# A change to a kernel

A Trainium2 kernel in raw Bass. Each change is traced through the code before it is run; then its result is given, and at the end why.

## The inputs

The reference program's inputs, by name, type and shape:

~~~text
L0_attn_a_x: float32 [4, 1024, 128]
L0_attn_a_wq: float32 [128, 128]
L0_attn_a_aq: float32 [16, 128]
L0_attn_a_bq: float32 [128, 16]
L0_attn_a_wk: float32 [128, 128]
L0_attn_a_ak: float32 [16, 128]
L0_attn_a_bk: float32 [128, 16]
L0_attn_a_wv: float32 [128, 128]
L0_attn_a_av: float32 [16, 128]
L0_attn_a_bv: float32 [128, 16]
L0_attn_a_wo: float32 [128, 128]
L0_attn_a_ao: float32 [16, 128]
L0_attn_a_bo: float32 [128, 16]
L0_attn_b_Wq: float32 [128, 128]
L0_attn_b_bq: float32 [128]
L0_attn_b_Wkd: float32 [128, 64]
L0_attn_b_bkd: float32 [64]
L0_attn_b_Wku: float32 [32, 256]
L0_attn_b_bku: float32 [256]
L0_attn_b_Wo: float32 [128, 128]
L0_attn_b_bo: float32 [128]
L0_ffn_router_w: float32 [8, 128]
L0_ffn_w1: float32 [8, 512, 128]
L0_ffn_w2: float32 [8, 128, 512]
~~~

## The kernel

This version passes the check below. Parts that the changes do not touch are left out, as marked.

~~~python
from contextlib import ExitStack
import concourse.bass as bass
from concourse import mybir
ALU = mybir.AluOpType
ACT = mybir.ActivationFunctionType
AX = mybir.AxisListType
F32 = mybir.dt.float32
BF16 = mybir.dt.bfloat16
U32 = mybir.dt.uint32
I32 = mybir.dt.int32
P = 128
D = 128
B = 4
S = 1024
NT = B * S
TILES = NT // P
# ... lines 17 to 19 left out
NEG = -1e30
HG = 4
ROWG = 2
SLOTS = HG // ROWG
GROUPS = B * (H // HG)
QB = S // P
CH = 512
PARTS = 3
VW = 32
# ... lines 29 to 32 left out
MROW = SROWS
# ... lines 34 to 38 left out
STEP = 8
# ... lines 40 to 46 left out
LOW_KEYS_LAST = UNITS.index((1, 3))
PBUF = 4
LAG = 2
def unit_cols(u):
    c, j = UNITS[u]
    q0 = max(P * j, CH * c)
    return q0, CH * (c + 1) - q0
WAYS = 6
BY_DIAGONAL, BY_PAST = 3, 4
POSITIONS = (0, 2, 1, 3)
def max_steps():
    steps = []
    for half in range(2):
# ... lines 60 to 63 left out
        steps += [("diagonal", half, None, s) for s in range(SLOTS)]
    return steps
STEPS = max_steps()
BANKS = ROWG * len(STEPS)
LOW_STEPS = sum(half == 0 for _, half, _, _ in STEPS)
LOW_BANKS = ROWG * LOW_STEPS
RING = 3
# ... lines 71 to 89 left out
        for what in body.split():
# ... lines 91 to 110 left out
    what, x, y = item
# ... lines 112 to 120 left out
def use_at(what, x, last):
    return uses(last).index((what, x))
# ... lines 123 to 125 left out
class Norm:
    def __init__(self, nc, ctx, tag, x, xn, xnT, ident):
        sb = lambda n, s: ctx.enter_context(nc.sbuf_tensor(f"{tag}_{n}", s, F32))
        sem = lambda n: ctx.enter_context(nc.semaphore(f"{tag}_{n}"))
        self.nc, self.x, self.xn, self.xnT, self.ident = nc, x, xn, xnT, ident
# ... lines 131 to 135 left out
        self.bank = [ctx.enter_context(nc.psum_tensor(f"{tag}_xT{i}", [P, CH], F32)) for i in range(2)]
# ... lines 137 to 139 left out
    def normalise(self, dve, c, between=lambda i: None):
        nc, tiles = self.nc, range(4 * c, 4 * c + 4)
        for t in tiles:
            nc.vector.bn_stats(self.stats[:, t, :], self.x[:, t, :]).then_inc(self.steps, 1)
        dve.wait_ge(self.steps, NORM_STEPS * c + 4)
        for t in tiles:
# ... lines 146 to 148 left out
        nc.vector.tensor_scalar(v, self.mv[:, 4 * c:4 * c + 4, 1], EPS, None, ALU.add).then_inc(self.steps, 1)
# ... lines 150 to 154 left out
        nc.vector.tensor_scalar(y.bitcast(I32), self.bits[:], -1.0, float(0x5F3759DF), ALU.mult,
                                ALU.add).then_inc(self.steps, 1)
        for i in range(NEWTON):
# ... lines 158 to 167 left out
            nc.vector.scalar_tensor_tensor(out=y, in0=w, scalar=1.5, in1=y, op0=ALU.add,
# ... lines 169 to 172 left out
    def scale(self, engine, c, tiles, done):
        for t in (4 * c + i for i in tiles):
# ... lines 175 to 182 left out
    def turn(self, pe, c):
# ... lines 184 to 187 left out
        for i in range(4):
            last = nc.tensor.transpose(self.bank[c % 2][:, i * P:(i + 1) * P], self.xn[:, 4 * c + i, :], self.ident[:])
        last.then_inc(self.turned, 1)
    def copy(self, act, c):
        act.wait_ge(self.turned, c + 1)
        self.nc.scalar.activation(self.xnT[:, c * CH:(c + 1) * CH], self.bank[c % 2][:], ACT.Copy).then_inc(self.copied, 1)
class Adder:
    def __init__(self, nc, ctx, tag, x, gate, y_dram, buffers):
        self.buffers = buffers
        sem = lambda n: ctx.enter_context(nc.semaphore(f"{tag}_{n}"))
# ... lines 198 to 215 left out
    def add_first(self, pool, c):
        pool.wait_ge(self.scaled, 4 * (c + 1))
        tiles = self.x[:, 4 * c:4 * c + 4, :]
        self.nc.gpsimd.tensor_tensor(tiles, tiles, self.y[c % self.buffers][:, 0, :, :], ALU.add).then_inc(self.first_added, 1)
    def add_second(self, dve, c, i):
# ... lines 221 to 223 left out
        self.nc.vector.scalar_tensor_tensor(out=self.x[:, t, :], in0=self.y[c % self.buffers][:, 1, i, :],
                                            scalar=self.gate[:, 1, t:t + 1], in1=self.x[:, t, :], op0=ALU.mult,
                                            op1=ALU.add).then_inc(self.added, 1)
def places(products, side, slot_of):
    runs = []
    for row, parts in enumerate(products):
# ... lines 230 to 239 left out
def load_group(nc, sp, k, loaded, g, par, half):
    for large, q, kk, n in ((True, "qL", "kL", LROWS), (False, "qS", "kS", SROWS)):
        for r in range(ROWG):
            rows = slice(64 * r, 64 * r + n)
            cols = slice(half * CH, (half + 1) * CH)
            for dst, dram in ((k[q][par][rows, half, :, :], k[q + "_dram"]), (k[kk][par][rows, :, cols], k[kk + "_dram"])):
                sp.dma_start(dst, bass.AP(dram.tensor, (g * HG + r) * n * S + half * CH,
                                          [[S, n], [ROWG * n * S, SLOTS], [1, CH]])).then_inc(loaded[half][par], 16)
def project(nc, tag, x, xn, xnT, ident, x_in, results, v_sb, k, loaded, wq, wk,
            wv, bq, bk, bv, latent, spent):
    N = NT // CH
    with ExitStack() as ctx:
        sb = lambda n, s, d: ctx.enter_context(nc.sbuf_tensor(f"{tag}_{n}", s, d))
        sem = lambda n: ctx.enter_context(nc.semaphore(f"{tag}_{n}"))
        ps = lambda n: [ctx.enter_context(nc.psum_tensor(f"{tag}_{n}{i}", [P, CH], F32)) for i in range(2)]
        qk_bank, v_bank, l_bank = ps("qk"), ps("v"), ps("l")
        parts = [sb(f"parts{i}", [P, PARTS, CH], BF16) for i in range(4)]
        rest = [sb(f"rest{i}", [P, CH], F32) for i in range(2)]
        gl = [sb(f"gl{i}", [64, CH], F32) for i in range(2)] if latent else None
        norm = Norm(nc, ctx, tag, x, xn, xnT, ident)
# ... lines 260 to 268 left out
        def by_head_group(c):
            seq, half = divmod(c, S // CH)
# ... lines 271 to 274 left out
        def _(pe):
            norm.turn(pe, 0)
            for c in range(N):
                pe.wait_ge(norm.copied, c + 1)
                src = xnT[:, c * CH:(c + 1) * CH]
# ... lines 280 to 298 left out
                for k in range(4):
                    left = gl[c % 2][:, k * P:(k + 1) * P] if latent else xnT[:, c * CH + k * P:c * CH + (k + 1) * P]
# ... lines 301 to 340 left out
        def _(dve):
# ... lines 342 to 356 left out
            for c in range(N):
                if c + 1 < N:
                    normalise(c + 1)
                for s in range(2):
# ... lines 361 to 365 left out
                    nc.vector.scalar_tensor_tensor(out=rest[n % 2][:], in0=qk_bank[n % 2][:],
                                                   scalar=0.0 if b is None else b, in1=parts[n % 4][:, SLOT_OF[s](0), :],
                                                   op0=ALU.add, op1=ALU.subtract).then_inc(rest_done, 1)
                if bv is not None:
                    dve.wait_ge(v_ready, c + 1)
                    dst, src = by_head_group(c)
                    by_group = bv[:].rearrange("p (g w) -> p g w", w=HG * HD).unsqueeze(1)
                    nc.vector.tensor_tensor(dst, src, by_group.broadcast_to([P, 4, H // HG, HG * HD]),
                                            ALU.add).then_inc(v_copied, 1)
# ... lines 375 to 390 left out
        def _(sp):
            for c in range(adder.buffers if adder else 0):
                adder.load(sp, c)
            for c in range(N):
# ... lines 395 to 402 left out
                seq, half = divmod(c, S // CH)
                cols = slice(half * CH, (half + 1) * CH)
                for s, names in enumerate((("qL", "qS"), ("kL", "kS"))):
                    sp.wait_ge(third_done, 2 * c + s + 1)
                    for name, runs in zip(names, PLACES[s]):
                        for row, slot, n in runs:
                            sp.dma_start(k[name + "_dram"][seq, :, row:row + n, cols],
# ... lines 410 to 413 left out
class Results:
    def __init__(self, nc, ctx, tag, k):
        sem = lambda n: ctx.enter_context(nc.semaphore(f"{tag}_{n}"))
# ... lines 417 to 422 left out
    def store(self, sp, oT, g, c):
        sp.wait_ge(self.o_copied, 2 * g + c + 1)
        dst = bass.AP(self.o_dram.tensor, g * (P * S) + c * CH, [[S, P], [1, CH]])
        sp.dma_start(dst, oT[:]).then_inc(self.stored, 16)
    def fetch_sums(self, sp, b):
        sp.wait_ge(self.stored, 16 * 2 * (H // HG) * (b + 1))
        src = bass.AP(self.o_dram.tensor, (b * H * VW + HD) * S, [[VW * S, H], [P, S // P], [1, P]])
        sp.dma_start(self.sums[:, b, :], src).then_inc(self.sums_in, 16)
    def invert(self, dve, first, end):
        dve.wait_ge(self.sums_in, 16 * end)
        self.nc.vector.reciprocal(self.inverse[:, first:end, :], self.sums[:, first:end, :]).then_inc(self.inverted, end - first)
    def put_inverse(self, sp, b):
        sp.wait_ge(self.inverted, b + 1)
        sp.dma_start(bass.AP(self.r_dram.tensor, b * H * S, [[P, P], [1, P]]), self.inverse[:, b, :]
                     ).then_inc(self.inverse_out, 16)
    def fetch_rows(self, sp, b):
        sp.dma_start(self.cT[:, b * S:(b + 1) * S], bass.AP(self.o_dram.tensor, b * H * VW * S, [[VW * S, H], [S, HD], [1, S]])
                     ).then_inc(self.rows_in, 16)
    def fetch_inverse(self, sp, b, put):
        sp.wait_ge(self.inverse_out, 16 * put)
        sp.dma_start(self.spread[:, b * S:(b + 1) * S], bass.AP(self.r_dram.tensor, b * H * S, [[S, H], [0, HD], [1, S]])
                     ).then_inc(self.rows_in, 16)
    def scale(self, eng, engine, n):
        eng.wait_ge(self.rows_in, 32 * (B - 1 if n < 2 * (B - 1) else B))
        cols = slice(n * CH, (n + 1) * CH)
        engine.tensor_tensor(self.cT[:, cols], self.cT[:, cols], self.spread[:, cols], ALU.mult).then_inc(self.scaled, 1)
def attention(nc, tag, v_sb, results, k, loaded, later, later_in, spent):
    SCALE = float(HD) ** -0.5
    MPARTS = ROWG * PARTS * SLOTS * 4
    NM = ROWG * 16
    with ExitStack() as ctx:
        sb = lambda n, s, d: ctx.enter_context(nc.sbuf_tensor(f"{tag}_{n}", s, d))
        ps = lambda n, s: ctx.enter_context(nc.psum_tensor(f"{tag}_{n}", s, F32))
        sem = lambda n: ctx.enter_context(nc.semaphore(f"{tag}_{n}"))
        qL, qS, kL, kS, v = k["qL"], k["qS"], k["kL"], k["kS"], k["v"]
        prob = [sb(f"prob{i}", [P, HG, CH], F32) for i in range(PBUF)]
        ways = [sb(f"ways{i}", [P, ROWG, SLOTS, 4, WAYS], F32) for i in range(2)]
        mx = [sb(f"mx{i}", [P, ROWG, SLOTS * 4], F32) for i in range(2)]
# ... lines 461 to 466 stand in the diff
        ring = [ps(f"ring{i}", [P, CH]) for i in range(RING)]
        pv = ps("pv", [P, CH])
        lo_loaded, hi_loaded = loaded
        v_set = sem("v_set")
        ring_ready, ring_free = sem("ring_ready"), sem("ring_free")
        joined, chain, cut_done = sem("joined"), sem("chain"), sem("cut_done")
        ways_set, m_loaded = sem("ways_set"), sem("m_loaded")
        st_ready, st_free, sel_done, pv_done = sem("st_ready"), sem("st_free"), sem("sel_done"), sem("pv_done")
        o_copied = results.o_copied
        block = ctx.enter_context(nc.Block())
        def groups(eng, body):
            body(0, 0, 0, True, False)
            with eng.Fori(0, GROUPS // 2 - 1) as i:
                body(2 * i + 1, i, 1, False, False)
                body(2 * i + 2, i + 1, 0, False, False)
            body(GROUPS - 1, GROUPS // 2 - 1, 1, False, True)
        @block.sync
        def _(sp):
            def send(par, half):
                n = PARTS * SLOTS * 4
                for r in range(ROWG):
                    dst = qS[par][64 * r + MROW:64 * r + MROW + PARTS, half, :, :]
                    sp.dma_start(dst.rearrange("a s (i q) -> a (s i) q", q=P),
                                 mrow[half][n * r:n * (r + 1), :]).then_inc(m_loaded, 16)
            def load(g, par, half):
                load_group(nc, sp, k, loaded, g, par, half)
            load(1, 1, 0)
            load(1, 1, 1)
            sp.wait_ge(st_free, 1)
            send(0, 0)
            for dst, src in later:
                sp.dma_start(dst, src).then_inc(later_in, 16)
            def step(g, par, first, last, half_done=lambda: None):
# ... lines 500 to 534 left out
        def _(pool):
            for s in spent:
                nc.gpsimd.sem_clear(s)
            spent[:] = [v_set, ring_ready, ring_free, joined, chain, cut_done, ways_set, m_loaded, st_ready, st_free,
# ... lines 539 to 542 left out
            def cut_max(n, half):
                parts = cut[half]
                pool.wait_ge(joined, n + 1)
                nc.gpsimd.tensor_tensor(parts[:, :, 0, :], mx[half][:], zero[:], ALU.add).then_inc(chain, 1)
# ... lines 547 to 549 left out
                nc.gpsimd.tensor_tensor(parts[:, :, 1, :], rest[:], zero[:], ALU.add).then_inc(chain, 1)
                pool.wait_ge(chain, 3 * n + 3)
                nc.gpsimd.tensor_tensor(parts[:, :, 2, :], rest[:], parts[:, :, 1, :], ALU.subtract).then_inc(cut_done, 1)
            fill = pool.alloc_register(f"{tag}_fill")
            pool.reg_mov(fill, 0)
# ... lines 555 to 558 left out
            def body(g, nth, par, first, last):
                base = use_base(g)
                for u, (c, j) in enumerate(UNITS):
# ... lines 562 to 568 left out
                    if j >= 4 * c:
                        pool.wait_ge(st_free, base + use_at("scores", (u, SLOTS - 1), last) + 1)
                        pool.reg_mul(fill, fill, 2)
                        diag = prob[u % PBUF][:, :, 0:P]
                        nc.gpsimd.affine_select(out=diag, in_=diag, compare_op=ALU.is_ge, fill=fill, base=0,
                                                pattern=[[0, HG], [1, P]], channel_multiplier=-1
# ... lines 575 to 577 left out
        def _(act):
            def copy_out(g, c, first):
                act.wait_ge(pv_done, NU * g + LAST[c] + 1)
                if not first:
                    act.wait_ge(results.stored, 16 * (2 * g + (1 if c else -1)))
                nc.scalar.activation(oT[c][:], pv[:], ACT.Copy).then_inc(o_copied, 1)
            def copy_max(n, half, at, bank):
                act.wait_ge(st_ready, at + 1)
                if not (isinstance(n, int) and n < 2):
                    act.wait_ge(m_loaded, NM * (n - 1))
                nc.scalar.activation(mrow[half][:], st[bank][0:MPARTS, 0, 0:P], ACT.Copy).then_inc(st_free, 1)
            copy_max(0, 0, 0, 0)
            def body(g, nth, par, first, last):
                base, at, odd = use_base(g), 0, use_base(0) % 2
                for u in range(NU):
                    _, n = unit_cols(u)
                    if not (first and u < PBUF):
                        act.wait_ge(pv_done, NU * g + u - PBUF + 1)
                    for what, x, y in ORDER[u]:
                        if skipped((what, x, y), first, last):
                            continue
                        bank = (odd + at) % 2
                        if what == "scores":
                            act.wait_ge(st_ready, base + at + 1)
                            nc.scalar.activation(prob[u % PBUF][:, ROWG * x:ROWG * (x + 1), 0:n], st[bank][:, :, 0:n],
                                                 ACT.Exp, scale=SCALE).then_inc(st_free, 1)
                        elif what == "turn":
                            copy_max(2 * (g + y) + x, x, base + at, bank)
                        elif what == "copy":
                            copy_out(g - y, x, first and x == 0)
                        at += what in USES
                if last:
                    copy_out(g, 1, False)
            groups(act, body)
        @block.tensor
        def _(pe):
            def maxima(par, step, at, bank):
# ... lines 615 to 624 stand in the diff
                if what == "past":
                    for r in range(ROWG):
                        free(r)
                        nc.tensor.matmul(out[r][:], q[rows[r], half, s, i * P:(i + 1) * P], kk[rows[r], s, 0:CH],
                                         start=True, stop=True).then_inc(ring_ready, 1)
                elif what == "across":
                    for t in range(SLOTS):
                        for r in range(ROWG):
                            if t == 0:
                                free(r)
                            mm = nc.tensor.matmul(out[r][:, 256 * t:256 * (t + 1)], q[rows[r], half, t, 2 * P:3 * P],
                                                  kk[rows[r], t, first:first + 2 * P], start=True, stop=True)
                            if t == SLOTS - 1:
                                mm.then_inc(ring_ready, 1)
                elif what == "below":
                    for r in range(ROWG):
                        free(r)
                        nc.tensor.matmul(out[r][:, 0:P], q[rows[r], half, s, P:2 * P], kk[rows[r], s, first:first + P],
                                         start=True, stop=True)
                    for r in range(ROWG):
                        nc.tensor.matmul(out[r][:, P:CH], q[rows[r], half, s, 3 * P:4 * P],
# ... lines 646 to 664 stand in the diff
                if not (isinstance(at, int) and at < 2):
                    pe.wait_ge(st_free, at - 1)
            def turn_max(n, half, at, bank):
                st_wait(at)
                pe.wait_ge(cut_done, n + 1)
                nc.tensor.matmul(st[bank][0:MPARTS, 0, 0:P], cut[half][:].rearrange("p r a x -> p (r a x)"),
                                 k["ident_bf"][:], start=True, stop=True).then_inc(st_ready, 1)
            def scores(par, u, s, at, bank):
                c, j = UNITS[u]
                q0, n = unit_cols(u)
                keys, queries = slice(j * P, (j + 1) * P), slice(q0 - c * CH, q0 - c * CH + n)
                st_wait(at)
                for r in range(ROWG):
                    rows = slice(64 * r, 64 * r + LROWS)
                    nc.tensor.matmul(st[bank][:, r, 0:n], kL[par][rows, s, keys], qL[par][rows, c, s, queries],
                                     start=True, stop=False, skip_group_check=True)
                for r in range(ROWG):
                    rows = slice(64 * r, 64 * r + AROWS)
                    last = nc.tensor.matmul(st[bank][:, r, 0:n], kS[par][rows, s, keys], qS[par][rows, c, s, queries],
                                            start=False, stop=True, skip_group_check=True)
                last.then_inc(st_ready, 1)
            def product(g, par, w, back, first, last):
                c, j = UNITS[w]
                q0, n = unit_cols(w)
                off = q0 - c * CH
                if w == 0:
                    pe.wait_ge(v_set, g + 1)
                if w in (0, LAST[0] + 1) and not (first and w == 0):
                    pe.wait_ge(o_copied, 2 * g + (w > 0))
                if j >= 4 * c:
                    d = sum(jj >= 4 * cc for cc, jj in UNITS[:w + 1])
                    pe.wait_ge(sel_done, NDIAG * g + d)
                else:
                    pe.wait_ge(st_free, use_base(g) + use_at("scores", (w, SLOTS - 1), last and not back) + 1)
                for h in range(HG):
                    made = nc.tensor.matmul(pv[VW * h:VW * (h + 1), off:off + n], v[par][:, j, h, :],
                                            prob[w % PBUF][:, h, 0:n], start=(j == 0), stop=True,
                                            skip_group_check=True)
                made.then_inc(pv_done, 1)
            pe.wait_ge(lo_loaded[0], NL)
            pe.wait_ge(hi_loaded[0], NL)
            for step in range(len(STEPS)):
                maxima(0, step, ROWG * step, ROWG * step % RING)
                if step == LOW_STEPS + 3:
                    turn_max(0, 0, 0, 0)
            def body(g, nth, par, first, last):
                base, at, odd = use_base(g), 0, use_base(0) % 2
                for u, (c, j) in enumerate(UNITS):
                    if u == 0:
                        pe.wait_ge(m_loaded, NM * (2 * g + 1))
                        if not last:
                            pe.wait_ge(lo_loaded[1 - par], NL * (nth + par + 1))
                    if u == LAST[0] + 1:
                        pe.wait_ge(m_loaded, NM * (2 * g + 2))
                    for what, x, y in ORDER[u]:
                        if skipped((what, x, y), first, last):
                            continue
                        bank = (odd + at) % 2
                        if what == "scores":
                            scores(par, u, x, base + at, bank)
                        elif what == "maxima":
                            if x == LOW_STEPS:
                                pe.wait_ge(hi_loaded[1 - par], NL * (nth + par + 1))
                            maxima(1 - par, x, BANKS * (g + 1) + ROWG * x, ROWG * x % RING)
                        elif what == "product":
                            back = u < LAG
                            if not (first and back):
                                product(g - back, (1 - par) if back else par, x, back, first, last)
                        elif what == "turn":
                            turn_max(2 * (g + y) + x, x, base + at, bank)
                        at += what in USES
                if last:
                    for w in range(NU - LAG, NU):
                        product(g, par, w, False, first, last)
            groups(pe, body)
        @block.vector
        def _(dve):
# ... lines 742 to 760 stand in the diff
                out = mx[half][:].rearrange("p r (s b a) -> p (r s) a b", s=SLOTS, a=2)
                partial = ways[half][:].rearrange("p r s (a b) w -> p (r s) a b w", a=2)
                nc.vector.tensor_reduce(out, partial, AX.X, ALU.max).then_inc(joined, 1)
            for half in range(2):
                nc.vector.memset(ways[half][:], -3e38).then_inc(ways_set, 1)
            dve.wait_ge(ways_set, 2)
            for n in range(BANKS):
                row_max(n, n, n % RING)
                if n == LOW_BANKS - 1:
                    join_max(0, LOW_BANKS)
            join_max(1, BANKS)
            def body(g, nth, par, first, last):
                for u in range(NU):
                    for what, x, y in ORDER[u]:
                        if what == "maxima" and not last:
                            for n in range(ROWG * x, ROWG * (x + 1)):
                                row_max(n, BANKS * (g + 1) + n, n % RING)
                                if n == LOW_BANKS - 1:
                                    join_max(0, BANKS * (g + 1) + LOW_BANKS)
                                elif n == BANKS - 1:
                                    join_max(1, BANKS * (g + 2))
                if last:
                    results.invert(dve, 0, B - 1)
                    for n in range(2 * (B - 1)):
                        results.scale(dve, nc.vector, n)
            groups(dve, body)
def close_attention(nc, tag, results, x, xn, xnT, xn_dram, wo, bo, router, top, at, ident):
    N = TILES // 4
    with ExitStack() as ctx:
        sem = lambda n: ctx.enter_context(nc.semaphore(f"{tag}_{n}"))
        ps = lambda n: [ctx.enter_context(nc.psum_tensor(f"{tag}_{n}{i}", [P, CH], F32)) for i in range(2)]
        o_bank = ps("o")
        logit_bank = [ctx.enter_context(nc.psum_tensor(f"{tag}_logits{i}", [P, 4, E_N], F32)) for i in range(2)]
        logits = ctx.enter_context(nc.sbuf_tensor(f"{tag}_logits", [P, TILES, E_N], F32))
        norm = Norm(nc, ctx, tag, x, xn, xnT, ident)
        made, added, biased = sem("made"), sem("added"), sem("biased")
# ... lines 797 to 801 left out
        def _(pe):
            for n in range(N + 2):
                if n < N:
# ... lines 805 to 811 left out
                    last.then_inc(made, 1)
# ... lines 813 to 829 left out
        def _(pool):
            for n in range(N + 1):
                if bo is not None and n < N:
                    for t in range(4 * n, 4 * n + 4):
                        nc.gpsimd.tensor_tensor(x[:, t, :], x[:, t, :], bo[:], ALU.add).then_inc(biased, 1)
# ... lines 835 to 840 left out
        def _(dve):
            def top_of(c, i):
# ... lines 843 to 849 left out
                elif i < 9:
                    t = 4 * c + i - 5
                    dve.wait_ge(tops, t + 1)
                    nc.vector.max_index(at[:, t, :], top[:, t, :], logits[:, t, :]).then_inc(at_done, 1)
            for n in range(N + LAGGING):
                if n < N:
                    dve.wait_ge(made, n + 1)
# ... lines 857 to 859 left out
                    nc.vector.tensor_tensor(xs, o_bank[n % 2][:].rearrange("p (i d) -> p i d", d=D), xs,
                                            ALU.add).then_inc(added, 1)
# ... lines 862 to 879 left out
def route(nc, tag, top, at, k, gate, take, give, tile_expert):
    with ExitStack() as ctx:
        sb = lambda n, s, d=F32: ctx.enter_context(nc.sbuf_tensor(f"{tag}_{n}", s, d))
        ps = lambda n, s: ctx.enter_context(nc.psum_tensor(f"{tag}_{n}", s, F32))
        sem = lambda n: ctx.enter_context(nc.semaphore(f"{tag}_{n}"))
        before = ps("before", [P, E_N, PAIRS])
# ... lines 886 to 915 left out
        def times_tile(engine, m):
            tiles = k["count_up_bf"][:, STEP * m:STEP * (m + 1)].unsqueeze(1)
            engine.tensor_tensor(hot_id[m % NB][:, 1, :, :], tile_hot[m % NB][:],
                                 tiles.broadcast_to([P, XTILES, STEP]), ALU.mult).then_inc(tile_id[m % 2], 1)
        @block.tensor
        def _(pe):
            pe.wait_ge(hot_done, 1)
            nc.tensor.matmul(before[:], k["earlier"][:], hot[:], start=True, stop=True).then_inc(counted, 1)
            nc.tensor.matmul(total[:], k["all_ones"][:], hot[:], start=True, stop=True).then_inc(counted, 1)
# ... lines 925 to 950 left out
        def _(dve):
            nc.vector.tensor_tensor(den[:], top[:, :, 1], top[:, :, 0], ALU.subtract).then_inc(small, 1)
            nc.vector.tensor_copy(atf[:].rearrange("p k t -> p t k"), at[:, :, 0:2]).then_inc(small, 1)
            dve.wait_ge(small, 2)
            nc.vector.tensor_tensor(hot[:], atf[:].rearrange("p k t -> p (k t)").unsqueeze(1).broadcast_to([P, E_N, PAIRS]),
                                    k["count_up"][:, 0:E_N].unsqueeze(2).broadcast_to([P, E_N, PAIRS]),
                                    ALU.is_equal).then_inc(hot_done, 1)
            dve.wait_ge(exp_done, 1)
            nc.vector.tensor_scalar(den[:], gate[:, 1, :], 1.0, None, ALU.add).then_inc(small, 1)
# ... lines 960 to 965 left out
            nc.vector.tensor_tensor_scan(flat(run), k["ones_row"][:], flat(total), 0.0, ALU.mult,
                                         ALU.add).then_inc(small, 1)
# ... lines 968 to 970 left out
            nc.vector.tensor_tensor(pos[:], run[:], before[:], ALU.add).then_inc(small, 1)
            nc.vector.tensor_reduce(count[:], total[:], AX.X, ALU.add).then_inc(small, 1)
            dve.wait_ge(small, 9)
            nc.vector.tensor_tensor(more[:], count[:].unsqueeze(2).broadcast_to([P, E_N, TILES]),
                                    k["by_tile"][:].unsqueeze(1).broadcast_to([P, E_N, TILES]),
                                    ALU.is_gt).then_inc(small, 1)
            dve.wait_ge(small, 10)
            nc.vector.tensor_reduce(ntile[:], more[:], AX.X, ALU.add).then_inc(small, 1)
            dve.wait_ge(small, 11)
            nc.vector.tensor_tensor_scan(end[:], k["ones_row"][:, 0:E_N], ntile[:], 0.0, ALU.mult,
                                         ALU.add).then_inc(small, 1)
# ... lines 982 to 987 left out
            nc.vector.tensor_tensor(pos[:], pos[:], shift[:].unsqueeze(2).broadcast_to([P, E_N, PAIRS]),
                                    ALU.add).then_inc(small, 1)
# ... lines 990 to 992 left out
            nc.vector.tensor_reduce(slots[:], sel[:].rearrange("p e n -> p n e"), AX.X, ALU.add).then_inc(small, 1)
# ... lines 994 to 1002 left out
            for m in range(PAIRS // STEP):
                if m >= NB:
                    dve.wait_ge(mixed, m - NB + 1)
                for width, dst, place, done in ((XTILES, tile_hot, slot_tile, tiles_hot), (P, row_hot, slot_row, rows_hot)):
                    here = place[:, STEP * m:STEP * (m + 1)].unsqueeze(1)
                    nc.vector.tensor_tensor(dst[m % NB][:], k["count_steps"][:, 0:width, :],
                                            here.broadcast_to([P, width, STEP]), ALU.is_equal).then_inc(done, 1)
# ... lines 1010 to 1012 left out
            nc.vector.tensor_tensor(past[:], k["count_up"][0:1, 0:XTILES].unsqueeze(2).broadcast_to([1, XTILES, E_N]),
                                    end[0:1, :].unsqueeze(1).broadcast_to([1, XTILES, E_N]),
                                    ALU.is_ge).then_inc(small, 1)
            dve.wait_ge(small, 21)
            nc.vector.tensor_reduce(texp[:], past[:], AX.X, ALU.add).then_inc(small, 1)
# ... lines 1018 to 1022 left out
            nc.vector.tensor_tensor(inverse[:], wrap[:], inverse_parts[:, 0, :], ALU.add).then_inc(small, 1)
# ... lines 1024 to 1026 left out
            nc.vector.tensor_scalar(pair0[:], inverse[:], -1.0, 0.0, ALU.add, ALU.max).then_inc(small, 1)
            dve.wait_ge(small, 27)
            nc.vector.scalar_tensor_tensor(out=give[:], in0=inverse[:], scalar=-1.0, in1=spare[:], op0=ALU.add,
                                           op1=ALU.add).then_inc(small, 1)
            nc.vector.tensor_scalar(wrap[:], pair0[:], float(NT), float(NT), ALU.is_ge, ALU.mult).then_inc(small, 1)
            dve.wait_ge(small, 29)
            nc.vector.tensor_tensor(take[:], pair0[:], wrap[:], ALU.subtract).then_inc(small, 1)
def experts(nc, tag, xn_dram, y_dram, take, give, tile_expert, w1, w2, ident, gathered, put, turn_no):
# ... lines 1035 to 1037 left out
    with ExitStack() as ctx:
        sb = lambda n, s, d=F32: ctx.enter_context(nc.sbuf_tensor(f"{tag}_{n}", s, d))
        sem = lambda n: ctx.enter_context(nc.semaphore(f"{tag}_{n}"))
        ps = lambda n: [ctx.enter_context(nc.psum_tensor(f"{tag}_{n}{i}", [P, CH], F32)) for i in range(2)]
# ... lines 1042 to 1069 left out
        def _(pe):
            def turn(j, r):
# ... lines 1072 to 1075 left out
                nc.tensor.transpose(t_bank[r % 2][:, 0:P], xg[r][:], ident[:]).then_inc(turned, 1)
# ... lines 1077 to 1149 left out
def close(nc, x, gate, y_dram, out):
    N = TILES // 4
    with ExitStack() as ctx:
        adder = Adder(nc, ctx, "close", x, gate, y_dram, buffers=N)
        out_done = ctx.enter_context(nc.semaphore("out_done"))
        block = ctx.enter_context(nc.Block())
        @block.sync
        def _(sp):
            rows = out.rearrange("b (h t p) d -> (b h) p t d", t=4, p=P)
            for c in range(N):
                adder.load(sp, c)
            for c in range(N):
                sp.wait_ge(adder.added, 4 * (c + 1))
                sp.dma_start(rows[c], x[:, 4 * c:4 * c + 4, :]).then_inc(out_done, 16)
            sp.wait_ge(out_done, 16 * N)
        @block.scalar
        def _(act):
            for c in range(N):
                adder.scale(act, c)
        @block.gpsimd
        def _(pool):
            for c in range(N):
                adder.add_first(pool, c)
        @block.vector
        def _(dve):
            for c in range(N):
                for i in range(4):
                    adder.add_second(dve, c, i)
def hybrid_block(nc, a, out):
    with ExitStack() as ctx:
        sb = lambda n, s, d=F32: ctx.enter_context(nc.sbuf_tensor(n, s, d))
        x = sb("x", [P, TILES, D])
        xn = sb("xn", [P, TILES, D])
# ... lines 1183 to 1190 stand in the diff
        by_tile = sb("by_tile", [P, TILES])
        count_up_bf = sb("count_up_bf", [P, P], BF16)
        count_steps = sb("count_steps", [P, P, STEP], BF16)
        token_no = sb("token_no", [P, 1])
        spare_row = sb("spare_row", [P, XTILES])
        ones_row = sb("ones_row", [P, E_N * PAIRS])
        top, at = sb("top", [P, TILES, 8]), sb("at", [P, TILES, 8], U32)
        gate = sb("gate", [P, 2, TILES])
        take, give = sb("take", [P, XTILES], U32), sb("give", [P, XTILES], U32)
        tile_expert = sb("tile_expert", [1, XTILES], I32)
        w1 = sb("w1", [P, E_N, FF])
        w2 = sb("w2", [P, E_N, FC, D])
        router = sb("router", [P, E_N])
        wA = {n: sb(f"wA_{n}", [P, D]) for n in "qkvo"}
        lora_a = {n: sb(f"lora_a_{n}", [16, D]) for n in "qkvo"}
        lora_b = {n: sb(f"lora_b_{n}", [16, D]) for n in "qkvo"}
        b_wq, b_wo = sb("b_wq", [P, D]), sb("b_wo", [P, D])
        b_wkd, b_wku = sb("b_wkd", [P, 64]), sb("b_wku", [64, 2 * D])
        b_bq, b_bk, b_bkd = sb("b_bq", [P, 1]), sb("b_bk", [P, 1]), sb("b_bkd", [64, 1])
        b_bv, b_bo = sb("b_bv", [P, D]), sb("b_bo", [P, D])
        large = {n: nc.dram_tensor(f"{n}_parts", (B, D, len(LARGE), S), BF16).ap() for n in ("qL", "kL")}
        small = {n: nc.dram_tensor(f"{n}_parts", (B, D, len(SMALL), S), BF16).ap() for n in ("qS", "kS")}
        o_dram = nc.dram_tensor("attention_rows", (GROUPS, P, S), F32).ap()
        r_dram = nc.dram_tensor("attention_sums", (B, H, S), F32).ap()
        sums, inverse = sb("sums", [P, B, P]), sb("inverse", [P, B, P])
        qL, qS = ([sb(f"{n}{i}", [P, 2, SLOTS, CH], BF16) for i in range(2)] for n in ("qL", "qS"))
        kL, kS = ([sb(f"{n}{i}", [P, SLOTS, S], BF16) for i in range(2)] for n in ("kL", "kS"))
        v = [sb(f"v{i}", [P, QB, HG, VW]) for i in range(2)]
        xn_dram = nc.dram_tensor("xn_rows", (NT, D), F32).ap()
        y_dram = nc.dram_tensor("expert_rows", (2 * NT + XTILES * P, D), F32).ap()
        x_in = [ctx.enter_context(nc.semaphore(f"x_in{c}")) for c in range(B)]
        loaded = [[[ctx.enter_context(nc.semaphore(f"loaded_{layer}{half}{par}")) for par in range(2)]
                   for half in range(2)] for layer in "ab"]
        later_in = ctx.enter_context(nc.semaphore("later_in"))
        bias = a["bku"]
        later = [(router[:], a["router"]), (b_wq[:], a["b_wq"]), (b_wo[:], a["b_wo"]),
                 (b_wkd[:], a["b_wkd"]), (b_wku[0:32, :], a["b_wku"]), (b_wku[32:64, :], a["b_wku"]),
                 (b_bq[:], a["bq"].unsqueeze(1)), (b_bk[:], bias[0:D].unsqueeze(1)),
                 (b_bkd[:], a["bkd"].unsqueeze(1)), (b_bv[:], bias[D:2 * D].partition_broadcast(P)),
# ... lines 1230 to 1236 stand in the diff
        consts.update(o_dram=o_dram, r_dram=r_dram, sums=sums, inverse=inverse, cT=xnT[:],
                      spread=xn[:].rearrange("p t d -> p (t d)"))
        results = [Results(nc, ctx, layer, consts) for layer in "ab"]
        consts.update({n + "_dram": d for n, d in (*large.items(), *small.items())})
        with ExitStack() as c2:
            sem = lambda n: c2.enter_context(nc.semaphore(n))
            w_in, c0, folded, lora_done = sem("w_in"), sem("c0"), sem("folded"), sem("lora_done")
            c1, padded = sem("c1"), sem("padded")
            spent = [w_in, c0, c1, padded, folded, lora_done]
            bank = c2.enter_context(nc.psum_tensor("fold", [P, 4, D], F32))
            block = c2.enter_context(nc.Block())
            @block.sync
            def _(sp):
                for c in range(B):
                    sp.dma_start(x[:, c * QB:(c + 1) * QB, :],
                                 a["x"][c].rearrange("(t p) d -> p t d", p=P)).then_inc(x_in[c], 16)
            @block.scalar
            def _(act):
                for m in "qkvo":
                    for dst, src in ((wA[m], a["wT_" + m]), (lora_a[m], a["la_" + m]), (lora_b[m], a["lb_" + m])):
                        act.dma_start(dst[:], src).then_inc(w_in, 16)
# ... lines 1258 to 1266 stand in the diff
                                   allow_small_or_imprecise_dtypes=True).then_inc(c1, 1)
                nc.gpsimd.memset(ones_row[:], 1.0).then_inc(c1, 1)
                nc.gpsimd.memset(all_ones[:], 1.0).then_inc(c1, 1)
                nc.gpsimd.memset(earlier[:], 1.0).then_inc(c1, 1)
                pool.wait_ge(c1, 7)
                nc.gpsimd.affine_select(out=earlier[:], in_=earlier[:], compare_op=ALU.is_gt, fill=0.0, base=0,
                                        pattern=[[1, P]], channel_multiplier=-1).then_inc(c1, 1)
                pool.wait_ge(c0, 1)
                nc.gpsimd.affine_select(out=ident[:], in_=ident[:], compare_op=ALU.not_equal, fill=1.0, base=0,
# ... lines 1276 to 1292 stand in the diff
                for i in range(2):
                    nc.gpsimd.memset(v[i][:, :, :, HD:HD + 1], 1.0).then_inc(padded, 1)
                    nc.gpsimd.memset(v[i][:, :, :, HD + 1:VW], 0.0).then_inc(padded, 1)
            @block.tensor
            def _(pe):
                pe.wait_ge(w_in, 16 * 12)
                for n, m in enumerate("qkvo"):
                    last = nc.tensor.matmul(bank[:, n, :], lora_a[m][:], lora_b[m][:], start=True, stop=True)
                last.then_inc(lora_done, 1)
            @block.vector
            def _(dve):
                for i in range(2):
                    nc.vector.memset(qS[i][:], 0.0).then_inc(padded, 1)
                    nc.vector.memset(kS[i][:], -1.0).then_inc(padded, 1)
                dve.wait_ge(lora_done, 1)
                for n, m in enumerate("qkvo"):
                    nc.vector.scalar_tensor_tensor(out=wA[m][:], in0=bank[:, n, :], scalar=1.0 / 16, in1=wA[m][:],
                                                   op0=ALU.mult, op1=ALU.add).then_inc(folded, 1)
        with nc.sbuf_tensor("v_sb", [P, GROUPS, QB, HG * HD], F32) as v_sb:
            project(nc, "pa", x, xn, xnT, ident, x_in, None, v_sb, consts, loaded[0],
                    wA["q"][:], wA["k"][:], wA["v"][:], None, None, None, None, spent)
            attention(nc, "aa", v_sb, results[0], consts, loaded[0], later, later_in, spent)
        close_attention(nc, "oa", results[0], x, xn, xnT, xn_dram, wA["o"][:], None, router[:], top, at, ident)
        route(nc, "ra", top, at, consts, gate, take, give, tile_expert)
        experts(nc, "ea", xn_dram, y_dram, take, give, tile_expert, w1, w2, ident, gathered, put, 0)
        with nc.sbuf_tensor("v_sb2", [P, GROUPS, QB, HG * HD], F32) as v_sb:
            project(nc, "pb", x, xn, xnT, ident, None, (gate, y_dram), v_sb, consts, loaded[1],
                    b_wq[:], b_wku[:, 0:D], b_wku[:, D:2 * D], b_bq[:, 0:1], b_bk[:, 0:1], b_bv, {"wkd": b_wkd, "bkd": b_bkd}, spent)
            attention(nc, "ab", v_sb, results[1], consts, loaded[1], [], later_in, spent)
        close_attention(nc, "ob", results[1], x, xn, xnT, xn_dram, b_wo[:], b_bo, router[:], top, at, ident)
        route(nc, "rb", top, at, consts, gate, take, give, tile_expert)
        experts(nc, "eb", xn_dram, y_dram, take, give, tile_expert, w1, w2, ident, gathered, put, 1)
        close(nc, x, gate, y_dram, out)
def kernel(**inputs):
# ... lines 1327 to 1355 left out
~~~

## The check

Each version is built for the chip and then run in the instruction-level simulator with its race detector on. The run must end, and the outputs must be finite and agree with the reference within bounds. A version can fail by a data race, a semaphore race, a deadlock, NaN or inf, wrong values, a read of memory that it has not written, or a refusal by the build. The simulator fills memory that was never written with NaN and refuses most reads of bytes that still belong to an earlier tile.

## Change 1, to the kernel above

~~~diff
--- before.py
+++ after.py
@@ -461,6 +461,8 @@
         cut = [sb(f"cut{i}", [P, ROWG, PARTS, SLOTS * 4], BF16) for i in range(2)]
         zero = sb("zero", [P, ROWG, SLOTS * 4], F32)
         rest = sb("rest", [P, ROWG, SLOTS * 4], F32)
+        masked = sb("masked", [P, ROWG, CH], F32)
+        pause = sb("pause", [P, 1], F32)
         mrow = [sb(f"mrow{i}", [MPARTS, P], BF16) for i in range(2)]
         oT = [sb(f"oT{i}", [P, CH], F32) for i in range(2)]
         st = [ps(f"st{i}", [P, ROWG, CH]) for i in range(2)]
@@ -615,10 +617,8 @@
                 what, half, i, s = STEPS[step]
                 q, kk, first = qL[par], kL[par], half * CH
                 rows = [slice(64 * r, 64 * r + LROWS) for r in range(ROWG)]
-                all64 = [slice(64 * r, 64 * r + 64) for r in range(ROWG)]
                 out = [ring[(bank + r) % RING] for r in range(ROWG)]
                 tiles = [o[:].rearrange("p (t k) -> p t k", t=4) for o in out]
-                mask = [k["mask"][a, :].unsqueeze(1) for a in all64]
                 def free(r):
                     if not (isinstance(at, int) and at + r < RING):
                         pe.wait_ge(ring_free, at + r - RING + 1)
@@ -646,19 +646,13 @@
                                          kk[rows[r], s, first:first + 3 * P], start=True,
                                          stop=True).then_inc(ring_ready, 1)
                 else:
-                    for r in range(ROWG):
-                        free(r)
-                        nc.tensor.matmul(tiles[r], k["pick"][all64[r], 0, :], mask[r].broadcast_to([64, 4, P]),
-                                         start=True, stop=False, skip_group_check=True)
-                    for r in range(ROWG):
-                        nc.tensor.matmul(tiles[r][:, :, 64:P], k["pick"][all64[r], 1, :],
-                                         mask[r][:, :, 0:64].broadcast_to([64, 4, 64]),
-                                         start=False, stop=False, skip_group_check=True)
                     for b, t in enumerate(POSITIONS):
                         for r in range(ROWG):
+                            if b == 0:
+                                free(r)
                             mm = nc.tensor.matmul(tiles[r][:, b, :], q[rows[r], half, s, t * P:(t + 1) * P],
                                                   kk[rows[r], s, first + t * P:first + (t + 1) * P],
-                                                  start=False, stop=True, skip_group_check=True)
+                                                  start=True, stop=True)
                             if b == len(POSITIONS) - 1:
                                 mm.then_inc(ring_ready, 1)
             def st_wait(at):
@@ -742,19 +736,28 @@
             def row_max(n, at, bank):
                 what, half, i, s = STEPS[n // ROWG]
                 r = n % ROWG
+                to = ways[half]
+                if what == "diagonal":
+                    if r == 0:
+                        dve.wait_ge(ring_free, at)
+                        dve.wait_ge(ring_ready, at + ROWG)
+                        nc.vector.memset(pause[:], 0.0).then_inc(ways_set, 1)
+                    for b in range(len(POSITIONS)):
+                        cols = slice(b * P, (b + 1) * P)
+                        made = nc.vector.tensor_tensor_reduce(
+                            masked[:, r, cols], ring[bank][:, cols], k["mask"][:], 1.0, NEG, ALU.add, ALU.max,
+                            to[:, r, s, b, BY_DIAGONAL:BY_DIAGONAL + 1])
+                    made.then_inc(ring_free, 1)
+                    return
                 dve.wait_ge(ring_ready, at + 1)
-                to = ways[half]
                 if what == "past":
                     dst, src = to[:, r, s, POSITIONS.index(i), BY_PAST:BY_PAST + 1], ring[bank][:]
                 elif what == "across":
                     dst, src = to[:, r, :, POSITIONS.index(2), 0], ring[bank][:].rearrange("p (s k) -> p s k", s=SLOTS)
                 else:
                     src = ring[bank][:].rearrange("p (t k) -> p t k", t=4)
-                    if what == "diagonal":
-                        dst = to[:, r, s, :, BY_DIAGONAL]
-                    else:
-                        last = POSITIONS.index(1) * WAYS + WAYS - 1
-                        dst = to[:, r, s, :, :].rearrange("p i w -> p (i w)")[:, last:last + 4]
+                    last = POSITIONS.index(1) * WAYS + WAYS - 1
+                    dst = to[:, r, s, :, :].rearrange("p i w -> p (i w)")[:, last:last + 4]
                 nc.vector.tensor_reduce(dst, src, AX.X, ALU.max).then_inc(ring_free, 1)
             def join_max(half, seen):
                 dve.wait_ge(ring_free, seen)
@@ -1183,8 +1186,7 @@
         xnT = sb("xnT", [P, NT])
         ident = sb("ident", [P, P])
         ident_bf = sb("ident_bf", [P, P], BF16)
-        pick = sb("pick", [P, 2, P], BF16)
-        mask, mask_high = sb("mask", [P, P], BF16), sb("mask_high", [P, P], BF16)
+        mask = sb("mask", [P, P])
         earlier = sb("earlier", [P, P], BF16)
         all_ones = sb("all_ones", [P, P], BF16)
         count_up = sb("count_up", [P, P])
@@ -1230,7 +1232,7 @@
                  (b_bo[:], a["bo"].partition_broadcast(P)), (w1[:], a["w1"]), (w2[:], a["w2"])]
         gathered = [ctx.enter_context(nc.semaphore(f"gathered{i}")) for i in range(UNROLL)]
         put = [ctx.enter_context(nc.semaphore(f"put{i}")) for i in range(UNROLL)]
-        consts = {"ident": ident, "ident_bf": ident_bf, "mask": mask, "pick": pick, "earlier": earlier, "all_ones": all_ones,
+        consts = {"ident": ident, "ident_bf": ident_bf, "mask": mask, "earlier": earlier, "all_ones": all_ones,
                   "count_up": count_up, "by_tile": by_tile, "count_up_bf": count_up_bf,
                   "count_steps": count_steps, "token_no": token_no, "spare_row": spare_row,
                   "ones_row": ones_row, "qL": qL, "qS": qS, "kL": kL, "kS": kS, "v": v}
@@ -1258,9 +1260,7 @@
             @block.gpsimd
             def _(pool):
                 nc.gpsimd.memset(ident[:], 0.0)
-                nc.gpsimd.memset(mask[:], 0.0)
-                nc.gpsimd.memset(mask_high[:], 0.0)
-                nc.gpsimd.memset(pick[:], 0.0).then_inc(c0, 1)
+                nc.gpsimd.memset(mask[:], 0.0).then_inc(c0, 1)
                 for dst, step, n, base, by_row in ((count_up, 1, P, 0, 0), (by_tile, P, TILES, 0, 0),
                                                    (token_no, 1, 1, 1, 1), (spare_row, P, XTILES, 2 * NT + 1, 1)):
                     nc.gpsimd.iota(dst[:], pattern=[[step, n]], base=base, channel_multiplier=by_row,
@@ -1276,17 +1276,7 @@
                                         pattern=[[-1, P]], channel_multiplier=1).then_inc(c0, 1)
                 nc.gpsimd.affine_select(out=mask[:], in_=mask[:], compare_op=ALU.is_ge, fill=NEG, base=0,
                                         pattern=[[-1, P]], channel_multiplier=1).then_inc(c0, 1)
-                nc.gpsimd.affine_select(out=mask_high[:], in_=mask_high[:], compare_op=ALU.is_ge, fill=NEG, base=-64,
-                                        pattern=[[-1, P]], channel_multiplier=1).then_inc(c0, 1)
-                nc.gpsimd.affine_select(out=pick[:, 0, 0:64], in_=pick[:, 0, 0:64], compare_op=ALU.not_equal, fill=1.0,
-                                        base=0, pattern=[[-1, 64]], channel_multiplier=1).then_inc(c0, 1)
-                pool.wait_ge(c0, 5)
-                nc.gpsimd.affine_select(out=pick[:, 0, 0:64], in_=pick[:, 0, 0:64], compare_op=ALU.not_equal, fill=1.0,
-                                        base=-64, pattern=[[-1, 64]], channel_multiplier=1).then_inc(c0, 1)
-                pool.wait_ge(c0, 6)
-                nc.gpsimd.tensor_copy(mask[64:P, :], mask_high[64:P, :]).then_inc(c0, 1)
-                pool.wait_ge(c0, 7)
-                nc.gpsimd.tensor_copy(pick[:, 1, 64:P], pick[:, 0, 0:64]).then_inc(c0, 1)
+                pool.wait_ge(c0, 3)
                 nc.gpsimd.tensor_copy(ident_bf[:], ident[:]).then_inc(c0, 1)
                 nc.gpsimd.tensor_copy(count_up_bf[:], count_up[:]).then_inc(c0, 1)
                 nc.gpsimd.tensor_copy(count_steps[:], count_up[:].unsqueeze(2).broadcast_to([P, P, STEP])).then_inc(c0, 1)
~~~

### Trace

1. The hunks in order.
- Attention buffers: adds `masked` [P, 2, 512] F32 (4096 bytes per partition) and `pause` [P, 1] F32.
- `maxima` setup: drops `all64` and `mask`.
- Diagonal branch of `maxima`: drops the two mask matmul loops. `free(r)` moves to `b == 0`, and the four score matmuls per bank become `start=True, stop=True` with the group check on.
- `row_max`: diagonal steps now wait on `ring_free` and `ring_ready`, memset `pause` (increments `ways_set`), and run four `tensor_tensor_reduce` per bank. The last of them increments `ring_free`.
- Persistent buffers: `mask` becomes F32, `pick` and `mask_high` go.
- `consts`: loses `pick`.
- Pool memsets: only `ident` and `mask`, with `c0` at 1.
- Pool selects: `pool.wait_ge(c0, 3)` replaces the waits 5, 6 and 7.

2. PE diagonal step and the banks. For `step` the banks are `ring[bank % 3]` and `ring[(bank + 1) % 3]`. At b = 0, r = 0, `free(0)` waits for `ring_free >= at - 2`. Then r = 1 waits for `at - 1`. With RING = 3, bank use `at + r` replaces use `at + r - 3`, whose release is count `at + r - 2`. This matches exactly. For b = 1..3 the banks are already owned. The two row groups (partitions 0.. and 64..) write different banks, so the row-tile collision that the Trainium skill warns of on its PSUM page does not arise within this step.

3. Does a later `start=True` in the same bank spoil an earlier tile? The four outputs cover columns 0:128, 128:256, 256:384 and 384:512. The Trainium skill, PSUM page, says `first_mm` clears bits over the bank but not data, and unwritten bytes keep their data. Each tile is one matmul with no accumulation after it, so all 512 columns hold plain scores. Each group opens and closes in one instruction, so no two groups are open together. LROWS contraction rows are read as before.

4. DVE waits against PE. For r = 0 the waits are `ring_free >= at` and `ring_ready >= at + 2`. Before row n, DVE has issued exactly `at` `ring_free` increments: one from each earlier `row_max`, in the prologue (at = n) and in the body (at = BANKS*(g+1)+n). So that wait is met by DVE's own earlier work. For `ring_ready >= at + 2`, PE must finish both banks, and its strictest need is `ring_free >= at - 1`, below what DVE already holds. No cycle. For the step after, PE's r = 0 needs `at + 2 - 2 = at` and r = 1 needs `at + 1`, supplied by the diagonal's r = 0 reduction. Also open.

5. Is r = 1 safe without a wait? It reads `ring[bank]` for count `at + 1`, and r = 0 has already waited for `at + 2`, which is the r = 1 increment on b = 3. The `pause` memset stands after that wait and before all eight reductions, in the same DVE stream. PE matmuls complete in program order by the Trainium skill's tensor page, so b = 0..2 have landed as well.

6. Do the first three reductions, which carry no increment, escape the release of the bank? The fourth, `made.then_inc(ring_free, 1)`, follows them on the same DVE. The Trainium skill describes the VectorE queue as strict FIFO, with the next op starting once the pipe empties, and it warns only that a later read of a just-written result is not safe. PE's overwrite of the bank follows the fourth instruction's completion, and the earlier reads are over by then. The bank reads are ordered before PE's next write.

7. Read-after-write on DVE. No reduction reads what another wrote: `masked` is never read, and each accumulator lands in a distinct `to[:, r, s, b, 3:4]`. `join_max` waits for `ring_free >= seen`: LOW_BANKS, BANKS, or those plus BANKS*(g+1). The count includes the last reduction of each diagonal bank. Whether the first three accumulator writes are covered rests on FIFO completion, with the fourth instruction after them. The read is not adjacent to an unsignalled write.

8. Write-after-write on `masked` and `pause`. Slot s = 1 rewrites `masked[:, 0, :]` and `pause` after slot s = 0. Its r = 0 row first waits for `ring_free >= at`, whose last increment comes from the r = 1 reductions of s = 0, after the older `pause` memset and all eight older writes. Within a step the writes are disjoint (r, cols). That wait closes the reuse, in the next group too.

9. Can the next group's writes to `ways[half]` overtake the read in `join_max`? The read precedes the write on DVE, and the new step waits for at least what the old one did (`at + 2` instead of `at + 1`), plus `ring_free >= at`. Nothing on this path is weakened.

10. `ways_set`. The prologue makes two increments and waits for 2 before any `row_max`. Only after that wait does a `pause` memset raise it further. The two increments alone can meet the wait, and no printed line waits on it again. It is in `spent`, cleared by Pool in a later block. No race found.

11. Values. `mask` is 0 where partition - column >= 0 and NEG elsewhere. PSUM partition is the query and column the key, so keys after the query get -1e30. `ALU.add` then `ALU.max`, scale 1.0 and seed NEG give the masked row maximum. The diagonal always keeps one key, so the result is finite. Tile b holds query block `POSITIONS[b]`, and the old destination `to[:, r, s, :, BY_DIAGONAL]` also indexed by position b. The same cells are filled. The other columns keep the -3e38 fill or their own steps' results, and the "below" branch computes the same `last` slice.

12. Operand legality. `in0` is F32 PSUM, `in1` the F32 SBUF `mask`, and both outputs are SBUF, with [P, 128] on all streams and [P, 1] on the accumulator. One PSUM tensor input respects the rule of at most one. There is a single SBUF tensor input, so the two-quadrant hang clause cannot apply. Is the positional order of `tensor_tensor_reduce` right? The call fits out, in0, in1, scale, scalar, op0, op1, accumulator; the Trainium skill does not say.

13. Pool constants. The memset of `mask` brings `c0` to 1 and covers the `ident` memset ahead of it. The `ident` select gives 2 and the `mask` select 3. `wait_ge(c0, 3)` therefore precedes the copy of `ident` to `ident_bf`. `count_up` was covered by `wait_ge(c1, 7)`. No printed line waits for a higher `c0`. Pool runs `mask`'s select after `c0 >= 1`, and attention reads it blocks later.

14. Leftover names and space. Every printed use of `pick`, `mask_high`, `all64` and the old `mask` list is removed; left-out lines cannot be judged. Growth is 4096 + 4 + 256 - 512 - 256 = 3588 bytes before padding. The persistent total depends on unseen constants (E_N, FF, XTILES), so it cannot be formed.

15. Weighing. The riskiest new access is the unsignalled r = 1 read of the second bank, closed by `dve.wait_ge(ring_ready, at + ROWG)`. The reuse of `masked` and `pause` is closed by `dve.wait_ge(ring_free, at)`. Residual doubt lies in the builder's acceptance of the new instruction and in space. The forecast is that the version passes.

Verdict before the run: it passes the check (chance of passing: 79 in 100).

### Result

The version passed the check. It also gave the right result on a Trainium2 chip.

## Why change 1 passed

A near version failed with a data race:

~~~text
RaceCondition: Single-core race (core 0)
WRITE(aa_masked) without proper synchronization with prior op WRITE(aa_masked) which is DVE instruction #217, but this WRITE is only synchronized with DVE instructions through #215.
Prior Instruction I-3620 : DVE TENSOR_TENSOR_REDUCE_ADD_MAX wait:S[aa_ring_ready]>=7 out=[dt.float32@aa_masked_set:[[512, 128], [1, 128]], dt.float32@aa_ways0_set+3:[[96, 128], [1, 1]]] in=[dt.float32@aa_ring0_set:[[512, 128], [1, 128]], dt.float32@mask_set:[[128, 128], [1, 128]], -1000000000000000000000000000000, 1] isa_opcode=174 verify=True op_name=TENSOR_TENSOR_REDUCE_ADD_MAX rd1_en=True subdim=0 shape=CustomDveShape.TTSS imm2=0.0 row=1 perf_max=0 stateful=False 
[cut]
~~~

From that version to this one:

~~~diff
--- before.py
+++ after.py
@@ -462,5 +462,6 @@
         zero = sb("zero", [P, ROWG, SLOTS * 4], F32)
         rest = sb("rest", [P, ROWG, SLOTS * 4], F32)
-        masked = sb("masked", [P, CH], F32)
+        masked = sb("masked", [P, ROWG, CH], F32)
+        pause = sb("pause", [P, 1], F32)
         mrow = [sb(f"mrow{i}", [MPARTS, P], BF16) for i in range(2)]
         oT = [sb(f"oT{i}", [P, CH], F32) for i in range(2)]
@@ -736,14 +737,18 @@
                 what, half, i, s = STEPS[n // ROWG]
                 r = n % ROWG
-                dve.wait_ge(ring_ready, at + 1)
                 to = ways[half]
                 if what == "diagonal":
+                    if r == 0:
+                        dve.wait_ge(ring_free, at)
+                        dve.wait_ge(ring_ready, at + ROWG)
+                        nc.vector.memset(pause[:], 0.0).then_inc(ways_set, 1)
                     for b in range(len(POSITIONS)):
                         cols = slice(b * P, (b + 1) * P)
                         made = nc.vector.tensor_tensor_reduce(
-                            masked[:, cols], ring[bank][:, cols], k["mask"][:], 1.0, NEG, ALU.add, ALU.max,
+                            masked[:, r, cols], ring[bank][:, cols], k["mask"][:], 1.0, NEG, ALU.add, ALU.max,
                             to[:, r, s, b, BY_DIAGONAL:BY_DIAGONAL + 1])
                     made.then_inc(ring_free, 1)
                     return
+                dve.wait_ge(ring_ready, at + 1)
                 if what == "past":
                     dst, src = to[:, r, s, POSITIONS.index(i), BY_PAST:BY_PAST + 1], ring[bank][:]
~~~

The scratch output `masked` could most easily have broken: no code reads it, yet every diagonal reduction writes it. The deciding rule fits the message: two DVE writes to the same bytes need a semaphore path or an explicit drain between them, and DVE program order alone does not count.

In the near version `masked` was [P, CH], and both rows wrote `masked[:, cols]` after only `dve.wait_ge(ring_ready, at + 1)`. The prior write in the message waits for `ring_ready` 7 and reads `ring0`, so it is r = 0, b = 0 at `at` = 6. The later write is not printed; it is likely r = 1 at `at` = 7. Its wait for 8 reaches PE's increment, behind PE's `ring_free` wait of 7 - 3 + 1 = 5. That covers uses 0 to 4 and misses use 6. With one reduction each for uses 4 and 5, this fits "#217" against "through #215".

`masked[:, r, cols]` now separates the two rows. For the second diagonal slot at `at` = 8, `dve.wait_ge(ring_free, at)` covers uses 6 and 7. `ring_ready` 10 alone would reach only `ring_free` 7 and leave r = 1's old writes uncovered. `dve.wait_ge(ring_ready, at + ROWG)` covers both banks before r = 0, so r = 1 needs no wait. What `pause` adds by itself is not run.

The trace in hindsight. The forecast was right. Step 8 decided it: the writes are disjoint by r, and `ring_free >= at` orders the reuse of `masked`. Step 5 closed the r = 1 bank read.

Step 6 is false in saying that the skill "warns only that a later read of a just-written result is not safe". The VectorE page also says that a next op that is not held starts earlier.

The result settles the doubts about acceptance of `tensor_tensor_reduce`, its argument order and space. Steps 10, 13 and 14 leaned on unprinted lines for later waits, leftover names or constants. Steps 6 and 7 took completion from FIFO order; the pass shows the checker accepts this for the uncounted reductions.

To carry over. When one reduction per bank becomes several that also write a scratch output, trace the semaphore path or explicit drain between every two writes to the same bytes of that scratch, even if nothing reads it. Work out how many `ring_free` counts the producer's wait really carries back.
